# A change to a kernel

A Trainium2 kernel in raw Bass for eight cores. Each change is traced through the code before it is run; then its result is given, and at the end why.

## The inputs

From the reference program:

~~~python
kernel_name = 'mk_macaron_d2_jaxref_1024_58c4aa'
~~~

The reference program's inputs, by name, type and shape, before any split over the cores:

~~~text
L0_attn_x: float32 [8, 2048, 1024]
L0_attn_Wq: float32 [1024, 1024]
L0_attn_Wk: float32 [1024, 1024]
L0_attn_Wv: float32 [1024, 1024]
L0_attn_Wo: float32 [1024, 1024]
L0_ffn_cn_w1: float32 [1024, 1024]
L0_ffn_cn_b1: float32 [1024]
L0_ffn_cn_w2: float32 [1024, 512]
L0_ffn_cn_b2: float32 [512]
L0_ffn_cn_w3: float32 [512, 256]
L0_ffn_cn_b3: float32 [256]
L0_ffn_cn_w4: float32 [256, 1]
L0_ffn_cn_b4: float32 [1]
L0_ffn_gc_w1: float32 [1024, 512]
L0_ffn_gc_b1: float32 [512]
L0_ffn_gc_w2: float32 [512, 256]
L0_ffn_gc_b2: float32 [256]
L0_ffn_gc_w3: float32 [256, 1]
L0_ffn_gc_b3: float32 [1]
L0_ffn_adaptive_range: float32 [1]
L1_attn_wq: float32 [1024, 1024]
L1_attn_bq: float32 [1024]
L1_attn_wk: float32 [1024, 1024]
L1_attn_bk: float32 [1024]
L1_attn_wv: float32 [1024, 1024]
L1_attn_bv: float32 [1024]
L1_attn_wo: float32 [1024, 1024]
L1_attn_bo: float32 [1024]
L1_ffn_W_fc: float32 [4096, 1024]
L1_ffn_ln_w: float32 [4096]
L1_ffn_ln_b: float32 [4096]
L1_ffn_W_proj: float32 [1024, 4096]
~~~

## The kernel

This version passes the check below. Parts that the changes do not touch are left out, as marked.

~~~python
import math
import numpy as np
import ml_dtypes
import concourse.bass as bass
import concourse.mybir as mybir
from concourse.alu_op_type import AluOpType as ALU
from concourse.bass_utils import run_bass_kernel_spmd
F32 = mybir.dt.float32
BF16 = mybir.dt.bfloat16
FP8 = mybir.dt.float8e4
AF = mybir.ActivationFunctionType
AX = mybir.AxisListType
NCORES = 8
SEQ = 2048
D = 1024
NCH = 8
HEADS = 16
HD = 64
GRP = 512
NGRP = 4
# ... lines 21 to 95 left out
class Sig:
    def __init__(self, nc, name, counts):
        self.sem = nc.alloc_semaphore(name)
# ... lines 99 to 102 left out
    def up(self, *key):
        self.n += 1
        self.new[key] = self.n
        return self.sem, 1
    def dma(self, *key):
        self.n += 16
        self.new[key] = self.n
        return self.sem, 16
    def at(self, *key):
        return 1 if self.old is None else self.old[key]
def own(inst, sig):
    inst._wait_ge(sig.sem, sig.n)
    return inst
# ... lines 116 to 119 left out
class Kern:
    def __init__(self, counts):
        nc = bass.Bass("TRN2", target_bir_lowering=False)
        self.nc = nc
        self.T, self.V, self.S, self.G, self.Q = nc.tensor, nc.vector, nc.scalar, nc.gpsimd, nc.sync
# ... lines 125 to 128 left out
        names = ["rg", "a1c", "a1cs0", "a1cs1", "a1xs0", "a1xs1", "a1xs2", "a1xs3", "a1xl0", "a1xl1", "a1xl2", "a1xl3", "a1x",
                 "a1wo", "a1rw", "a1pj", "a1sq", "a1ro", "a1rt", "a1nb", "a1nba", "a1sc", "a1exp", "a1msk", "a1pv",
                 "a1ln", "a1rr", "a1cp", "a1ov", "lx_b", "lx_sq", "lx_st", "lx_row", "lx_var", "lx_inv", "lx_n",
                 "f0w_cn1", "f0w_cn2", "f0w_cn3", "f0w_gc1t", "f0w_gc2t", "f0wrep", "f0xl0", "f0xl1", "f0xl2", "f0xl3",
                 "f0fl0", "f0fl1", "f0fl2", "f0fl3", "f0st0", "f0st1", "f0st2", "f0st3", "f0gx", "f0gmm", "f0gt", "f0gf",
                 "f0uv", "f0u", "f0v", "f0h1", "f0h2mm", "f0h2", "f0h3mm", "f0h3", "f0zmm", "f0th", "f0row", "f0r", "f0b",
# ... lines 135 to 141 stand in the diff
            self.sigs[n] = Sig(nc, n, counts)
# ... lines 143 to 147 left out
    def declare_io(self):
# ... lines 149 to 152 left out
        T("xT", [D, SEQ])
        d["y"] = nc.dram_tensor("y", [D, SEQ], F32, kind="ExternalOutput")
# ... lines 155 to 163 left out
        d["xs_a"] = nc.dram_tensor("xs_a", [D, SEQ], F32, kind="Internal")
        d["xs_b"] = nc.dram_tensor("xs_b", [D, SEQ], F32, kind="Internal")
        d["lnxs"] = nc.dram_tensor("lnxs", [D, SEQ], BF16, kind="Internal")
        d["wfcq_d"] = nc.dram_tensor("wfcq_d", [D, 4096], FP8, kind="Internal")
        d["wprq_d"] = nc.dram_tensor("wprq_d", [4096, D], FP8, kind="Internal")
        for k, v in make_consts().items():
            d[k] = nc.inline_tensor(v, k)
    def alloc(self):
        nc = self.nc
        self.off = (int(nc.sbuf_base) + 31) // 32 * 32
        self.sb = {}
        so = {}
        def at(name, shape, dtype, off=None):
            nbytes = int(np.prod(shape[1:])) * {BF16: 2, FP8: 1, F32: 4}[dtype]
            if off is None:
                off = self.off
                self.off = off + ((nbytes + 31) // 32) * 32
            self.sb[name] = nc.alloc_sbuf_tensor_at(name, list(shape), dtype, offset=off).ap()
            so[name] = off
# ... lines 183 to 213 left out
        r1 = self.off
        K = 1024
# ... lines 216 to 219 left out
        at("f0xb", [128, NCH, GRP], BF16, off=r1 + 88 * K)
        at("f0xsq", [128, NCH, GRP], BF16, off=r1 + 56 * K)
        at("cn1", [128, NCH, D], BF16, off=r1 + 96 * K)
        at("cn1n", [128, 4, D], BF16, off=r1 + 112 * K)
        at("cn2", [128, NCH, 512], BF16, off=r1 + 120 * K)
        at("cn3", [128, 4, 256], BF16, off=r1 + 128 * K)
        for i in range(2):
            at(f"f0pre{i}", [128, 2, GRP], BF16, off=r1 + (130 + 2 * i) * K)
            at(f"f0h1b{i}", [128, NCH, GRP], BF16, off=r1 + (150 + 8 * i) * K)
            at(f"f0h2b{i}", [128, 4, GRP], BF16, off=r1 + (166 + 4 * i) * K)
# ... lines 230 to 235 stand in the diff
        at("gc1t", [128, NCH, 512], BF16, off=r1 + 174 * K)
# ... lines 237 to 246 left out
        at("f0gh2", [128, 2], BF16, off=o + 1216)
# ... lines 248 to 255 stand in the diff
        at("a0wk", [128, NCH, D], BF16, off=r1 + 112 * K)
        at("a0P", [128, 16, GRP], BF16, off=r1 + 96 * K)
# ... lines 258 to 266 stand in the diff
        at("gacc", [128, 64], F32, off=r1 + 168 * K)
# ... lines 268 to 270 left out
        at("a0xb", [128, NCH, GRP], BF16, off=r1 + 176 * K)
        at("a0xsq", [128, NCH, GRP], BF16, off=r1 + 184 * K)
# ... lines 273 to 294 stand in the diff
        for i in range(2):
# ... lines 296 to 298 left out
        at("a1xn", [128, NCH, GRP], BF16, off=r1 + 152 * K)
# ... lines 300 to 307 stand in the diff
        at("a1qsq1", [128, GRP], BF16, off=r1 + 150 * K)
# ... lines 309 to 317 left out
    def sp_init(self):
        s, Q, sb, d = self.s, self.Q, self.sb, self.d
        for src, t in CONSTS:
            Q.dma_start(sb[t], d[src].ap()).then_inc(*s["cld"].dma(t))
        Q.dma_start(sb["bvst"], d["l1bv"].ap()).then_inc(*s["cld"].dma("all"))
        Q.wait_ge(s["bvcast"].sem, s["bvcast"].at())
    def dve_init(self):
        s, V, sb = self.s, self.V, self.sb
# ... lines 326 to 328 left out
        bv = sb["srow"].bitcast(BF16)[0:1, 0:D]
# ... lines 330 to 333 left out
    def pe_init(self):
        s, T, sb = self.s, self.T, self.sb
        T.wait_ge(s["bvcast"].sem, s["bvcast"].at())
        T.wait_ge(s["cld"].sem, s["cld"].at("all"))
        bv = sb["srow"].bitcast(BF16)[0:1, 0:D]
        for ng in range(2):
            T.matmul(self.pbig[:, ng * 512:(ng + 1) * 512], sb["ones_row"], bv[:, ng * 512:(ng + 1) * 512],
# ... lines 341 to 347 stand in the diff
        if call == "a":
# ... lines 349 to 352 left out
        gs = sb["gsc"]
        V.tensor_scalar(sb["f0s"][:, 0:1], gs[:, 0:1], 0.5, None, ALU.mult).then_inc(*s["f0wrep"].up(call, 4))
        V.tensor_scalar(sb["f0s"][:, 1:2], gs[:, 1:2], 0.5, None, ALU.mult).then_inc(*s["f0wrep"].up(call, 5))
        V.tensor_scalar(sb["f0s"][:, 2:3], gs[:, 2:3], 0.3, None, ALU.mult).then_inc(*s["f0wrep"].up(call, 6))
        V.tensor_scalar(sb["f0s"][:, 3:4], gs[:, 2:3], -0.7, 0.1, ALU.mult, ALU.add).then_inc(*s["f0wrep"].up(call, 7))
        V.wait_ge(s["f0w_cn1"].sem, s["f0w_cn1"].at(call))
# ... lines 359 to 374 stand in the diff
            elif t < 3:
                Q.wait_ge(s["f0pre"].sem, s["f0pre"].at(call, 9, 3))
            else:
                Q.wait_ge(s["f0pre"].sem, s["f0pre"].at(call, 11, 3))
            Q.dma_start(self.sb[f"f0fx{t}"], src[:, :, t * GRP:(t + 1) * GRP]).then_inc(*s[f"f0fl{t}"].dma(call))
        for t in range(NGRP):
            Q.wait_ge(s["f0fin"].sem, s["f0fin"].at(call, t, 3))
            Q.dma_start(dst[:, :, t * GRP:(t + 1) * GRP], self.sb[f"f0fx{t}"]).then_inc(*s[f"f0st{t}"].dma(call))
        for t in range(NGRP):
            Q.wait_ge(s[f"f0st{t}"].sem, s[f"f0st{t}"].at(call))
    def pe_f0_xst(self, call, t):
        s, T, sb = self.s, self.T, self.sb
        T.wait_ge(s["lx_b"].sem, s["lx_b"].at(call, t))
# ... lines 388 to 396 left out
    def pe_f0_uv(self, call, t, m):
        s, T, sb, pbig = self.s, self.T, self.sb, self.pbig
        xn = sb["xn"][:, :, t * GRP:(t + 1) * GRP]
# ... lines 400 to 402 left out
            T.wait_ge(s["lx_n"].sem, s["lx_n"].at(call, t, 3))
            if t == 0:
                T.wait_ge(s["f0w_cn1"].sem, s["f0w_cn1"].at(call))
# ... lines 406 to 423 left out
        s, T, sb = self.s, self.T, self.sb
# ... lines 425 to 442 left out
        s, T, sb = self.s, self.T, self.sb
# ... lines 444 to 458 left out
        s, T, sb = self.s, self.T, self.sb
# ... lines 460 to 470 left out
        s, T, sb = self.s, self.T, self.sb
# ... lines 472 to 522 left out
        s, S, sb = self.s, self.S, self.sb
        S.wait_ge(s["lx_b"].sem, s["lx_b"].at(call, t))
# ... lines 525 to 529 left out
        s, S, sb = self.s, self.S, self.sb
# ... lines 531 to 534 left out
        s, S, sb, pbig = self.s, self.S, self.sb, self.pbig
# ... lines 536 to 542 left out
        s, S, sb = self.s, self.S, self.sb
# ... lines 544 to 546 left out
            S.wait_ge(s["f0pre"].sem, s["f0pre"].at(call, i, m // 2))
# ... lines 548 to 550 left out
        s, S, sb = self.s, self.S, self.sb
# ... lines 552 to 556 left out
        s, S, sb = self.s, self.S, self.sb
# ... lines 558 to 561 left out
                S.wait_ge(s["lx_n"].sem, s["lx_n"].at(call, 3, 3))
        S.wait_ge(s["f0h3mm"].sem, s["f0h3mm"].at(call, i, m))
        S.activation(sb["f0h3b"][:, m, :], self.f0_bank(i, "h3", m), AF.Gelu, bias=sb["bias_cn3"][:, m:m + 1]).then_inc(*s["f0h3"].up(call, i, m))
    def act_f0_th(self, call, i):
        s, S, sb = self.s, self.S, self.sb
# ... lines 567 to 572 left out
        dst = sb["f0be"][:, t, :] if cyc == 0 else sb["tmpa"]
        S.activation(dst, self.pb[7], AF.Tanh, bias=sb["f0s"][:, 0:1], scale=0.5).then_inc(*s["f0th"].up(call, i))
    def act_f0_gc(self, call, k):
        s, S, sb = self.s, self.S, self.sb
# ... lines 577 to 642 left out
    def dve_f0_cast(self, call, t):
        s, V, sb = self.s, self.V, self.sb
        V.wait_ge(s[f"f0xl{t}"].sem, s[f"f0xl{t}"].at(call))
# ... lines 646 to 652 stand in the diff
        if t:
            V.wait_ge(s["lx_n"].sem, s["lx_n"].at(call, t - 1, 3))
        V.tensor_scalar(sb["tmpb"], self.pb[6], 1.0 / D, None, ALU.mult).then_inc(*s["lx_row"].up(call, t, "mu"))
        own(V.tensor_tensor(sb["tmpa"], sb["tmpb"], sb["tmpb"], ALU.mult), s["lx_row"]).then_inc(*s["lx_row"].up(call, t, "sq"))
# ... lines 657 to 663 stand in the diff
        m22 = sb["m2b"].unsqueeze(1).to_broadcast([128, 2, GRP])
        for k in range(4):
            V.tensor_tensor(xn[:, 2 * k:2 * k + 2, :], xt[:, 2 * k:2 * k + 2, :], inv2, ALU.mult).then_inc(*s["lx_n"].up(call, t, "x", k))
        V.wait_ge(s["lx_n"].sem, s["lx_n"].n)
        for k in range(4):
            V.tensor_tensor(xn[:, 2 * k:2 * k + 2, :], xn[:, 2 * k:2 * k + 2, :], m22, ALU.subtract).then_inc(*s["lx_n"].up(call, t, k))
        own(V.reduce_sum(sb["f0gp"][:, t, :], xn, AX.X), s["lx_n"]).then_inc(*s["f0gx"].up(call, t))
    def dve_f0_u(self, call, t, m):
        s, V, sb = self.s, self.V, self.sb
# ... lines 673 to 675 left out
        s, V, sb = self.s, self.V, self.sb
# ... lines 677 to 682 left out
        s, V, sb = self.s, self.V, self.sb
# ... lines 684 to 690 left out
        s, V, sb = self.s, self.V, self.sb
# ... lines 692 to 698 left out
        V.wait_ge(s["f0pre"].sem, s["f0pre"].n)
# ... lines 700 to 715 left out
        s, V, sb = self.s, self.V, self.sb
# ... lines 717 to 720 left out
            V.wait_ge(s["f0pre"].sem, s["f0pre"].n)
# ... lines 722 to 728 left out
        s, V, sb = self.s, self.V, self.sb
# ... lines 730 to 739 left out
            own(V.tensor_tensor(pre, pre, U[:, ks, :], ALU.add), b).then_inc(*s["f0pre"].up(call, i, k))
        else:
            if k:
                V.wait_ge(s["f0pre"].sem, s["f0pre"].n)
            V.tensor_tensor(tmp, U[:, ks, :], a2, ALU.mult).then_inc(*b.up(call, i, k, 1))
            own(V.tensor_tensor(pre, pre, tmp, ALU.add), b).then_inc(*s["f0pre"].up(call, i, k))
    def dve_f0_final(self, call, t):
        s, V, sb = self.s, self.V, self.sb
        xn, x, f = sb["xn"][:, :, t * GRP:(t + 1) * GRP], sb[f"f0fx{t}"], s["f0y"]
        V.wait_ge(s["f0row"].sem, s["f0row"].at(call, 8 + t))
        V.wait_ge(s["f0pre"].sem, s["f0pre"].n)
# ... lines 751 to 767 left out
    def dve_ffn0(self, call):
        s, V = self.s, self.V
# ... lines 770 to 808 left out
        self.dve_f0_final(call, 2)
# ... lines 810 to 826 stand in the diff
                Q.wait_ge(s["qout"].sem, s["qout"].at(n - 5))
            k = self.q_slot(n)
            Q.dma_start(sb[f"qst{k}"], self.q_src(n)).then_inc(*s[f"qld{k}"].dma(n))
# ... lines 830 to 833 left out
    def q_src(self, n):
        w, c, m0 = self.q_piece(n)
        return self.d[("wfcT", "wprT")[w]].rearrange("(c p) m -> p c m", p=128)[:, c, m0:m0 + 1024]
# ... lines 837 to 839 left out
    def pool_a0_weights(self, names):
        s, G, sb, d = self.s, self.G, self.sb, self.d
        for w in names:
            G.dma_start(sb["a0w" + w], d["l0w" + w].rearrange("(c p) m -> p c m", p=128)).then_inc(*s["a0w" + w].dma())
    def pool_a0_early(self):
# ... lines 845 to 853 stand in the diff
        for t in range(NGRP):
            if t == 0:
                G.wait_ge(s["a0gev"].sem, s["a0gev"].at("v", 15))
            else:
                G.wait_ge(s["a0st"].sem, s["a0st"].at(t - 1))
            G.dma_start(sb["a0xr"], src[:, :, t * GRP:(t + 1) * GRP]).then_inc(*s["a0xr"].dma(t))
# ... lines 860 to 876 stand in the diff
        s, T, sb = self.s, self.T, self.sb
        T.wait_ge(s["lx_b"].sem, s["lx_b"].at(t))
        if t:
            T.wait_ge(s["lx_var"].sem, s["lx_var"].at(t - 1))
        for c in range(NCH):
            T.matmul(self.pb[6], sb["ones_sq"], sb["a0xb"][:, c, :], start=(c == 0), stop=(c == 7))
# ... lines 883 to 896 left out
        s, T, sb = self.s, self.T, self.sb
# ... lines 898 to 908 left out
        s, T, sb = self.s, self.T, self.sb
        T.wait_ge(s["lx_n"].sem, s["lx_n"].at(t, 3))
# ... lines 911 to 918 left out
        s, T, sb = self.s, self.T, self.sb
# ... lines 920 to 929 left out
        s, T, sb = self.s, self.T, self.sb
# ... lines 931 to 940 left out
        s, T, sb = self.s, self.T, self.sb
# ... lines 942 to 954 left out
        s, T, sb = self.s, self.T, self.sb
# ... lines 956 to 978 left out
        s, T, sb = self.s, self.T, self.sb
# ... lines 980 to 1003 left out
        s, S, sb = self.s, self.S, self.sb
        S.wait_ge(s["lx_b"].sem, s["lx_b"].at(t))
# ... lines 1006 to 1010 left out
        s, S, sb = self.s, self.S, self.sb
# ... lines 1012 to 1015 left out
        s, S = self.s, self.S
        n = self.a0n["S"]
        self.a0n["S"] += 1
        S.wait_ge(s["a0mm"].sem, s["a0mm"].at(*key))
        S.activation(dst, self.a0_ring(n), AF.Copy).then_inc(*s["a0gev"].up(*key))
    def act_a0_absload(self, n):
        s, S = self.s, self.S
        S.dma_start(self.sb[f"qst{n % 3}"], self.q_src(n)).then_inc(*s[f"qla{n % 3}"].dma(n))
    def act_a0_abs(self):
        s, S, sb = self.s, self.S, self.sb
# ... lines 1026 to 1030 left out
            S.wait_ge(s["qabs"].sem, s["qabs"].at(n - 1))
# ... lines 1032 to 1038 left out
        s, S, sb = self.s, self.S, self.sb
# ... lines 1040 to 1054 left out
        sb = self.sb
# ... lines 1056 to 1061 left out
        s, S, sb = self.s, self.S, self.sb
# ... lines 1063 to 1067 left out
        s, S, sb = self.s, self.S, self.sb
# ... lines 1069 to 1074 left out
    def act_a0(self):
        s, S, sb = self.s, self.S, self.sb
# ... lines 1077 to 1080 left out
        self.act_a0_xsq(2)
        self.act_a0_xinv(2)
# ... lines 1083 to 1093 stand in the diff
                self.act_a0_abs()
# ... lines 1095 to 1100 stand in the diff
            if t + 1 < NGRP:
                self.act_a0_q(t + 1)
                self.act_a0_v(t + 1)
# ... lines 1104 to 1114 stand in the diff
        if t:
            V.wait_ge(s["lx_n"].sem, s["lx_n"].at(t - 1, 3))
        V.tensor_scalar(sb["tmpb"], self.pb[6], 1.0 / D, None, ALU.mult).then_inc(*s["lx_row"].up(t, "mu"))
        own(V.tensor_tensor(sb["tmpa"], sb["tmpb"], sb["tmpb"], ALU.mult), s["lx_row"]).then_inc(*s["lx_row"].up(t, "sq"))
# ... lines 1119 to 1125 stand in the diff
        m22 = sb["m2b"].unsqueeze(1).to_broadcast([128, 2, GRP])
        for k in range(4):
            V.tensor_tensor(xn[:, 2 * k:2 * k + 2, :], xt[:, 2 * k:2 * k + 2, :], inv2, ALU.mult).then_inc(*s["lx_n"].up(t, "x", k))
        V.wait_ge(s["lx_n"].sem, s["lx_n"].n)
        for k in range(4):
            V.tensor_tensor(xn[:, 2 * k:2 * k + 2, :], xn[:, 2 * k:2 * k + 2, :], m22, ALU.subtract).then_inc(*s["lx_n"].up(t, k))
    def dve_a0_norm(self, t):
        s, V, sb = self.s, self.V, self.sb
# ... lines 1134 to 1137 left out
    def dve_a0_mask(self, t):
        s, V, sb = self.s, self.V, self.sb
        for j in range(4):
# ... lines 1141 to 1143 left out
            if kc == 0:
                V.wait_ge(s["a0tri"].sem, s["a0tri"].at())
            V.tensor_tensor(blk, blk, sb["tri"], ALU.mult).then_inc(*s["a0msk"].up(t, j))
    def dve_a0_out(self, t):
        s, V, sb = self.s, self.V, self.sb
# ... lines 1149 to 1153 left out
        for m in range(NCH):
            V.wait_ge(s["a0pv"].sem, s["a0pv"].at(t, m))
# ... lines 1156 to 1158 left out
            if m == 0:
                V.wait_ge(s["a0xr"].sem, s["a0xr"].at(t))
            own(V.tensor_tensor(sb["a0xr"][:, m, :], sb["a0xr"][:, m, :], sb["tmpb"], ALU.add), s["a0ov"]).then_inc(*s["a0res"].up(t, m))
# ... lines 1162 to 1165 left out
    def dve_quant(self, count):
        s, V, sb = self.s, self.V, self.sb
        for n in range(self.a0n["V"], self.a0n["V"] + count):
            w = self.q_piece(n)[0]
            thr, nthr = sb["scal"][:, 1 + 2 * w:2 + 2 * w], sb["scal"][:, 2 + 2 * w:3 + 2 * w]
# ... lines 1171 to 1180 stand in the diff
        s, V, sb = self.s, self.V, self.sb
        f, q = s["qfin"], sb["qt8"]
        V.wait_ge(s["qabs"].sem, s["qabs"].at(32 * w + 31))
# ... lines 1184 to 1187 left out
        V.tensor_scalar(sb["scal"][:, 1 + 2 * w:2 + 2 * w], q[:, 2 + w:3 + w], 0.5, None, ALU.mult).then_inc(*f.up("thr", w))
        V.tensor_scalar(sb["scal"][:, 2 + 2 * w:3 + 2 * w], q[:, 2 + w:3 + w], -0.5, None, ALU.mult).then_inc(*f.up("neg", w))
        V.wait_ge(f.sem, f.n)
    def dve_a0(self):
        self.dve_a0_cast(0)
        for t in range(NGRP):
# ... lines 1194 to 1216 left out
    def sp_a1(self):
        s, Q, sb, d = self.s, self.Q, self.sb, self.d
# ... lines 1219 to 1235 left out
        for m in range(4):
            Q.wait_ge(s[f"a1xs{m}"].sem, s[f"a1xs{m}"].at(NGRP - 1, m + 4))
    def sp_a1_xload(self, t, m, now=False):
        s, Q = self.s, self.Q
# ... lines 1240 to 1245 left out
        Q.dma_start(self.sb[f"a1xr{m % 4}"], self.d["xs_b"].rearrange("(c p) t -> p c t", p=128)[:, m, t * GRP:(t + 1) * GRP]).then_inc(*s[f"a1xl{m % 4}"].dma(t, m))
    def pool_a1(self):
        s, G, sb, d = self.s, self.G, self.sb, self.d
        def xload(t):
            G.wait_ge(s["a1pj"].sem, s["a1pj"].at(t - 1, "v", 7))
            G.dma_start(sb["a1xn"], d["xs_b"].rearrange("(c p) t -> p c t", p=128)[:, :, t * GRP:(t + 1) * GRP]).then_inc(*s["a1x"].dma(t))
        for m in range(NCH):
            G.dma_start(sb[f"a1wo{m}"], d["l1wo"].rearrange("(c p) m -> p c m", p=128)[:, :, m * 128:(m + 1) * 128]).then_inc(*s["a1wo"].dma(m))
        for t in range(1, NGRP):
            xload(t)
        G.wait_ge(s["a1pj"].sem, s["a1pj"].at(NGRP - 1, "v", 7))
        self.f1_wfc(G, "b")
    def pool_a1_early(self):
# ... lines 1259 to 1265 stand in the diff
        for w in "kv":
            G.dma_start(sb["a1w" + w], d["l1w" + w].rearrange("(c p) m -> p c m", p=128)).then_inc(*s["a0w" + w].dma("a1"))
    def pe_a1_ring(self, sig, *key):
# ... lines 1269 to 1273 left out
        self.a1last["ring", n % 2] = sig, key
        return self.pb[6 + n % 2]
    def pe_a1_pair(self, sig, *key):
# ... lines 1277 to 1289 left out
        s, T, sb = self.s, self.T, self.sb
        w = "q" if b < 8 else "k"
        if b == 0:
            T.wait_ge(s["lx_n"].sem, s["lx_n"].at("a1", t, 3))
# ... lines 1294 to 1300 left out
        s, T, sb = self.s, self.T, self.sb
# ... lines 1302 to 1308 left out
    def pe_a1_step(self, t, k):
        s, T, sb = self.s, self.T, self.sb
        xn = sb["a1xn"]
# ... lines 1312 to 1334 left out
                T.wait_ge(s["a0wv"].sem, s["a0wv"].at("a1"))
# ... lines 1336 to 1345 left out
        s, T, sb = self.s, self.T, self.sb
# ... lines 1347 to 1350 left out
            T.wait_ge(s["a1wo"].sem, s["a1wo"].at(7))
# ... lines 1352 to 1356 left out
        s, T, sb = self.s, self.T, self.sb
# ... lines 1358 to 1368 left out
        s, T, sb = self.s, self.T, self.sb
# ... lines 1370 to 1403 left out
        s, S, sb = self.s, self.S, self.sb
# ... lines 1405 to 1429 left out
    def act_a1_exp(self, i):
        s, S, sb = self.s, self.S, self.sb
# ... lines 1432 to 1436 left out
        src = self.a1_pair(i).rearrange("p (h q) -> p h q", h=2)[:, :, o:GRP]
        S.activation(sb[f"a1P{i % 4}"][:, :, o:GRP], src, AF.Exp, bias=sb["a1neg"][:, t % 2, p:p + 1], scale=0.125).then_inc(*s["a1exp"].up(i))
    def act_a1_ln(self, i):
        s, S, sb = self.s, self.S, self.sb
# ... lines 1441 to 1445 left out
        s, S, sb = self.s, self.S, self.sb
# ... lines 1447 to 1464 left out
    def dve_a1_step(self, t, k):
        s, V, sb = self.s, self.V, self.sb
        xn, x = sb["a1xn"], s["lx_n"]
# ... lines 1468 to 1486 left out
        if 4 <= k < 20:
            b = k - 4
            m = b % 8
            raw, dst = sb[f"a1raw{b % 2}"], self.a1_roped(t, b)
# ... lines 1491 to 1537 left out
        s, V, sb = self.s, self.V, self.sb
# ... lines 1539 to 1544 left out
        s, V, sb = self.s, self.V, self.sb
# ... lines 1546 to 1553 left out
        s, V, sb = self.s, self.V, self.sb
# ... lines 1555 to 1559 left out
        s, V, sb = self.s, self.V, self.sb
# ... lines 1561 to 1563 left out
    def dve_a1(self):
        s, V, sb = self.s, self.V, self.sb
# ... lines 1566 to 1585 left out
        for m in range(NCH):
            self.dve_a1_wo(NGRP - 1, m)
    def sp_ffn1(self, call):
        s, Q, sb, d = self.s, self.Q, self.sb, self.d
        dst = d["xs_b"] if call == "a" else d["y"]
        def load(t):
# ... lines 1592 to 1600 stand in the diff
            Q.wait_ge(s["f1ep"].sem, s["f1ep"].at(call, t, NCH - 1))
            Q.dma_start(dst.rearrange("(c p) t -> p c t", p=128)[:, :, t * GRP:(t + 1) * GRP], sb[f"xt{t % 2}"]).then_inc(*s[f"f1st{t % 2}"].dma(call, t))
            if t + 2 < NGRP:
                load(t + 2)
        for t in (NGRP - 2, NGRP - 1):
            Q.wait_ge(s[f"f1st{t % 2}"].sem, s[f"f1st{t % 2}"].at(call, t))
    def f1_wfc(self, e, call):
        s, sb, d = self.s, self.sb, self.d
        for k in range(4):
            ks = slice(k * 1024, (k + 1) * 1024)
            e.dma_start(sb["wfcq"][:, :, ks], d["wfcq_d"].rearrange("(c p) m -> p c m", p=128)[:, :, ks]).then_inc(*s[f"f1wf{k}{call}"].dma())
    def pe_ffn1_cols(self):
        s, T, sb = self.s, self.T, self.sb
        T.wait_ge(s["f1wp"].sem, s["f1wp"].at("a"))
        T.wait_ge(s["cwsplit"].sem, s["cwsplit"].at("all"))
        for m in range(NCH):
            for c in range(32):
                i = T.matmul(self.pb[6][:, m * 4:m * 4 + 4], sb["wprq"][:, c, m * 128:(m + 1) * 128], sb["wcols"][:, c, :],
                             start=(c == 0), stop=(c == 31))
        i.then_inc(*s["cwmm"].up())
    def dve_ffn1_split(self):
        s, V, sb = self.s, self.V, self.sb
        for j, w in ((0, "lnw"), (2, "lnb")):
            V.tensor_copy(sb["wcols"][:, :, j], sb[w]).then_inc(*s["cwsplit"].up(w))
            own(V.tensor_tensor(sb["wcols"][:, :, j + 1], sb[w], sb["wcols"][:, :, j], ALU.subtract), s["cwsplit"]).then_inc(*s["cwsplit"].up(w, 1))
        s["cwsplit"].new[("all",)] = s["cwsplit"].n
    def dve_ffn1_cols(self):
        s, V, sb = self.s, self.V, self.sb
# ... lines 1629 to 1632 left out
        own(V.tensor_tensor(sb["ncw"], sb["ncw"], cols[:, :, 1], ALU.subtract), s["cwev"]).then_inc(*s["cwev"].up(2))
        own(V.scalar_tensor_tensor(sb["hcb"], cols[:, :, 3], 0.5, sb["hcb"], ALU.mult, ALU.add), s["cwev"]).then_inc(*s["cwev"].up(3))
    def pe_ffn1_xstat(self, call, t):
        s, T, sb = self.s, self.T, self.sb
        T.wait_ge(s["lx_b"].sem, s["lx_b"].at("f1" + call, t))
# ... lines 1638 to 1647 left out
        s, T, sb, pbig = self.s, self.T, self.sb, self.pbig
# ... lines 1649 to 1680 left out
                        T.wait_ge(s["f1gs"].sem, s["f1gs"].at(call, t, c // 2))
# ... lines 1682 to 1684 left out
                    T.wait_ge(s["f1accq"].sem, s["f1accq"].at(call, t, 15))
# ... lines 1686 to 1693 left out
        s, S, sb = self.s, self.S, self.sb
        if k == 0:
            S.wait_ge(s["lx_b"].sem, s["lx_b"].at("f1" + call, t))
# ... lines 1697 to 1700 left out
        s, S, sb = self.s, self.S, self.sb
# ... lines 1702 to 1704 left out
    def act_ffn1(self, call):
        s, S, sb, pbig = self.s, self.S, self.sb, self.pbig
# ... lines 1707 to 1710 left out
        def square(t, p):
            if p >= 4:
                S.wait_ge(s["f1accq"].sem, s["f1accq"].at(call, t, p - 4))
            elif t:
                S.wait_ge(s["f1accq"].sem, s["f1accq"].at(call, t - 1, 12 + p))
            S.wait_ge(s["f1g"].sem, s["f1g"].at(call, t, 2 * p + 1))
            S.activation(sb[f"gsq{p % 4}"], sb[f"g{p % 4}"], AF.Square).then_inc(*s["f1q"].up(call, t, p))
        for t in range(NGRP):
            for p in range(16):
                if p >= 4:
                    S.wait_ge(s["f1accs"].sem, s["f1accs"].at(call, t, p - 4))
                    S.wait_ge(s["f1q"].sem, s["f1q"].at(call, t, p - 4))
                elif t:
                    S.wait_ge(s["f1accs"].sem, s["f1accs"].at(call, t - 1, 12 + p))
                    S.wait_ge(s["f1q"].sem, s["f1q"].at(call, t - 1, 12 + p))
# ... lines 1726 to 1731 left out
                if t + 1 < NGRP and p >= 12:
                    self.act_ffn1_xsq(call, t + 1, p - 12)
            square(t, 15)
            if t + 1 < NGRP:
                self.act_ffn1_xinv(call, t + 1)
            S.wait_ge(s["f1hvar"].sem, s["f1hvar"].at(call, t))
            S.activation(sb["hinv"], sb["hinv"], AF.Ln, bias=sb["scal"][:, 0:1]).then_inc(*s["f1xact"].up(call, t, "h"))
# ... lines 1739 to 1745 stand in the diff
        V.tensor_copy(sb["xb"], sb[f"xt{t % 2}"]).then_inc(*s["lx_b"].up("f1" + call, t))
    def dve_ffn1_xrows(self, call, t):
        s, V, sb = self.s, self.V, self.sb
        V.wait_ge(s["lx_st"].sem, s["lx_st"].at("f1" + call, t))
        if t:
            V.wait_ge(s["f1ln"].sem, s["f1ln"].at(call, t - 1, 3))
        V.tensor_scalar(sb["tmpb"], self.pb[4], 1.0 / D, None, ALU.mult).then_inc(*s["lx_row"].up("f1" + call, t, "mu"))
        own(V.tensor_tensor(sb["tmpa"], sb["tmpb"], sb["tmpb"], ALU.mult), s["lx_row"]).then_inc(*s["lx_row"].up("f1" + call, t, "sq"))
        own(V.scalar_tensor_tensor(sb["tmpa"], self.pb[5], 1.0 / D, sb["tmpa"], ALU.mult, ALU.subtract), s["lx_row"]).then_inc(*s["lx_var"].up("f1" + call, t))
    def dve_ffn1_lnx(self, call, t):
        s, V, sb = self.s, self.V, self.sb
        lnx, xb = sb[f"lnx{t % 2}"], sb["xb"]
        V.wait_ge(s["lx_inv"].sem, s["lx_inv"].at("f1" + call, t))
        V.tensor_tensor(sb["m2b"], sb["tmpb"], sb["invb"], ALU.mult).then_inc(*s["lx_row"].up("f1" + call, t, "m2"))
        if t >= 2:
            V.wait_ge(s["f1fc"].sem, s["f1fc"].at(call, t - 2, 31))
        V.wait_ge(s["lx_row"].sem, s["lx_row"].at("f1" + call, t, "m2"))
        for k in range(4):
            for c in (2 * k, 2 * k + 1):
                i = V.tensor_tensor(lnx[:, c, :], xb[:, c, :], sb["invb"], ALU.mult)
            i.then_inc(*s["lx_row"].up("f1" + call, t, "x", k))
        V.wait_ge(s["lx_row"].sem, s["lx_row"].n)
        for k in range(4):
            for c in (2 * k, 2 * k + 1):
                i = V.tensor_tensor(lnx[:, c, :], lnx[:, c, :], sb["m2b"], ALU.subtract)
            i.then_inc(*s["f1ln"].up(call, t, k))
    def dve_ffn1(self, call):
        s, V, sb, pbig = self.s, self.V, self.sb, self.pbig
# ... lines 1774 to 1776 left out
            self.dve_ffn1_split()
        self.dve_ffn1_xrows(call, 0)
        self.dve_ffn1_lnx(call, 0)
        for t in range(NGRP):
            xt = sb[f"xt{t % 2}"]
            for p in range(16):
                g, gq = sb[f"g{p % 4}"], sb[f"gsq{p % 4}"]
                V.wait_ge(s["f1g"].sem, s["f1g"].at(call, t, 2 * p + 1))
                if p == 0 and t:
                    V.wait_ge(s["f1pr"].sem, s["f1pr"].at(call, t - 1, 7))
                for j in range(2):
                    i = V.tensor_scalar(sb["gs"][:, 2 * p + j, :], g[:, j, :], sb["lnw"][:, 2 * p + j:2 * p + j + 1], None, ALU.mult)
                i.then_inc(*s["f1gs"].up(call, t, p))
                if p == 0:
                    if t:
                        V.wait_ge(s["f1hst"].sem, s["f1hst"].at(call, t - 1))
                    V.tensor_copy(sb["accs"], g).then_inc(*s["f1accs"].up(call, t, p))
                else:
                    own(V.tensor_tensor(sb["accs"], sb["accs"], g, ALU.add), s["f1accs"]).then_inc(*s["f1accs"].up(call, t, p))
                V.wait_ge(s["f1q"].sem, s["f1q"].at(call, t, p))
                if p == 0:
                    V.tensor_copy(sb["accq"], gq).then_inc(*s["f1accq"].up(call, t, p))
                else:
                    own(V.tensor_tensor(sb["accq"], sb["accq"], gq, ALU.add), s["f1accq"]).then_inc(*s["f1accq"].up(call, t, p))
# ... lines 1801 to 1809 left out
            V.tensor_scalar(sb["hmu"], self.pb[4], 1.0 / 4096.0, None, ALU.mult).then_inc(*s["f1hrow"].up(call, t, "mu"))
            own(V.tensor_tensor(sb["hinv"], sb["hmu"], sb["hmu"], ALU.mult), s["f1hrow"]).then_inc(*s["f1hrow"].up(call, t, "sq"))
            own(V.scalar_tensor_tensor(sb["hinv"], self.pb[5], 1.0 / 4096.0, sb["hinv"], ALU.mult, ALU.subtract),
                s["f1hrow"]).then_inc(*s["f1hvar"].up(call, t))
            for m in range(NCH):
                V.wait_ge(s["f1pr"].sem, s["f1pr"].at(call, t, m))
                i = V.scalar_tensor_tensor(sb["ep1"], sb["hmu"], sb["ncw"][:, m:m + 1], prb[m % 3], ALU.mult, ALU.add)
# ... lines 1817 to 1879 left out
    def pool(self):
        G = self.G
        for ph in self.order:
            if ph == "ffn0a":
                self.pool_ffn0_weights("a")
# ... lines 1885 to 1890 stand in the diff
                self.pool_a1_early()
            elif ph == "attn1":
                self.pool_a1()
            self.fence(G, ph)
# ... lines 1895 to 1928 left out
~~~

## The check

Each version is built for the chip and then run in the instruction-level simulator with its race detector on. The run must end, and the outputs must be finite and agree with the reference within bounds. A version can fail by a data race, a semaphore race, a deadlock, NaN or inf, wrong values, a read of memory that it has not written, or a refusal by the build. The simulator fills memory that was never written with NaN and refuses most reads of bytes that still belong to an earlier tile.

## Change 1, to the kernel above

~~~diff
--- before.py
+++ after.py
@@ -135,7 +135,7 @@
                  "f0pre", "f0y", "f0fin", "phase", "cld", "qfin", "qfinmm", "qlt", "qout", "f1ln", "f1fc", "f1g", "f1q",
                  "f1gs", "f1accs", "f1accq", "f1hst", "f1hrow", "f1hvar", "f1hinv", "f1pr", "f1t1", "f1t2", "f1ep", "cwsplit",
                  "cwmm", "cwev", "f1wf0a", "f1wf1a", "f1wf2a", "f1wf3a", "f1wf0b", "f1wf1b", "f1wf2b", "f1wf3b", "f1wp", "f1xact", "bvcast", "bvmm", "bvev", "qld0",
-                 "qld1", "qld2", "qld3", "qld4", "qla0", "qla1", "qla2", "qst0", "qst1", "qabs", "a0tri", "a0wq", "a0wk", "a0wv", "a0wo", "a0xr", "a0st",
+                 "qld1", "qld2", "qld3", "qld4", "qla0", "qla1", "qla2", "qst0", "qst1", "qst2", "qst3", "qabs", "a0tri", "a0wq", "a0wk", "a0wv", "a0wo", "a0xr", "a0st",
                  "a0mm", "a0gev", "a0qsq", "a0nmm", "a0mx", "a0nba", "a0nb", "a0sc", "a0exp", "a0msk", "a0sum", "a0rec",
                  "a0pv", "a0ov", "a0res", "f1x0", "f1x1", "f1st0", "f1st1", "eps"]
         for n in names:
@@ -230,6 +230,7 @@
         at("gc2t", [128, 4, 256], BF16, off=r1 + 130 * K)
         at("f0xtA", [128, NCH, GRP], F32, off=r1 + 134 * K)
         at("f0xtB", [128, NCH, GRP], F32, off=r1 + 158 * K)
+        at("f0xtC", [128, NCH, GRP], F32, off=r1 + 64 * K)
         for i, o in enumerate((134, 32, 64, 48)):
             at(f"f0fx{i}", [128, NCH, GRP], F32, off=r1 + o * K)
         at("f0al", [128, 4, GRP], F32, off=r1 + 174 * K)
@@ -248,8 +249,8 @@
         at("f0s", [128, 16], F32, off=o + 1248)
         at("f0tmp", [128, 2, GRP], BF16, off=o + 2048)
         at("v_tm", [128, 16, D], BF16, off=r1 + 32 * K)
-        at("a0wv", [128, NCH, D], BF16, off=r1 + 32 * K)
-        at("a0wo", [128, NCH, D], BF16, off=r1 + 48 * K)
+        at("a0wv", [128, NCH, D], BF16, off=r1 + 96 * K)
+        at("a0wo", [128, NCH, D], BF16, off=r1 + 112 * K)
         at("a0G", [128, NCH, D], BF16, off=r1 + 80 * K)
         at("a0Wvo", [128, NCH, D], BF16, off=r1 + 64 * K)
         at("a0wq", [128, NCH, D], BF16, off=r1 + 96 * K)
@@ -258,9 +259,9 @@
         at("a0xr", [128, NCH, GRP], F32, off=r1 + 112 * K)
         for i in range(2):
             at(f"a0qp{i}", [128, NCH, GRP], BF16, off=r1 + (128 + 8 * i) * K)
-            at(f"a0xt{i}", [128, NCH, GRP], F32, off=r1 + (144 + 16 * i) * K)
             at(f"qlt{i}", [128, 1024], BF16, off=r1 + (160 + 2 * i) * K)
             at(f"qout{i}", [128, 1024], FP8, off=r1 + (164 + i) * K)
+            at(f"qout{2 + i}", [128, 1024], FP8, off=r1 + (174 + i) * K)
         for i, o in enumerate((144, 148, 152, 156, 170)):
             at(f"qst{i}", [128, 1024], F32, off=r1 + o * K)
         at("a0junk", [128, 1024], BF16, off=r1 + 166 * K)
@@ -273,22 +274,22 @@
         at("a0qs", [128, NCH, GRP], BF16, off=r1 + 184 * K)
         for i in range(2):
             at(f"lnx{i}", [128, NCH, GRP], BF16, off=r1 + 8 * i * K)
-            at(f"xt{i}", [128, NCH, GRP], F32, off=r1 + (120 + 16 * i) * K)
-        at("xb", [128, NCH, GRP], BF16, off=r1 + 16 * K)
-        at("wprq", [128, 32, D], FP8, off=r1 + 24 * K)
-        at("gs", [128, 32, GRP], BF16, off=r1 + 56 * K)
+            at(f"xt{i}", [128, NCH, GRP], F32, off=r1 + (134 - 16 * i) * K)
+        at("wprq", [128, 32, D], FP8, off=r1 + 16 * K)
+        at("gs", [128, 32, GRP], BF16, off=r1 + 48 * K)
         at("wcols", [128, 32, 4], BF16, off=so["a1tri"])
-        at("wfcq", [128, NCH, 4096], FP8, off=r1 + 88 * K)
+        at("wfcq", [128, NCH, 4096], FP8, off=r1 + 80 * K)
         for i in range(4):
-            at(f"g{i}", [128, 2, GRP], BF16, off=r1 + (152 + 2 * i) * K)
-            at(f"gsq{i}", [128, 2, GRP], BF16, off=r1 + (160 + 2 * i) * K)
-        at("accs", [128, 2, GRP], F32, off=r1 + 168 * K)
-        at("accq", [128, 2, GRP], F32, off=r1 + 172 * K)
-        for i, n in enumerate(("hmu", "hinv", "ep1", "ep2")):
-            at(n, [128, GRP], F32, off=r1 + (176 + 2 * i) * K)
-        at("xsq", [128, NCH, GRP], BF16, off=r1 + 184 * K)
+            at(f"g{i}", [128, 2, GRP], BF16, off=r1 + (150 + 2 * i) * K)
+            at(f"gsq{i}", [128, 2, GRP], BF16, off=r1 + (158 + 2 * i) * K)
+        at("accs", [128, 2, GRP], F32, off=r1 + 166 * K)
+        at("accq", [128, 2, GRP], F32, off=r1 + 170 * K)
+        for n, o in (("hmu", 112), ("hinv", 114), ("ep1", 116), ("ep2", 190)):
+            at(n, [128, GRP], F32, off=r1 + o * K)
+        at("xb", [128, NCH, GRP], BF16, off=r1 + 174 * K)
+        at("xsq", [128, NCH, GRP], BF16, off=r1 + 182 * K)
         at("bvst", [1, D], F32, off=r1)
-        for w, o in (("q", 0), ("k", 88), ("v", 104)):
+        for w, o in (("q", 0), ("k", 80), ("v", 96)):
             at("a1w" + w, [128, NCH, D], BF16, off=r1 + o * K)
         at("a1k", [128, NCH, SEQ], BF16, off=r1 + 16 * K)
         at("a1v", [128, 16, D], BF16, off=r1 + 48 * K)
@@ -300,8 +301,8 @@
         for i in range(4):
             at(f"a1xr{i}", [128, GRP], F32, off=r1 + (160 + 2 * i) * K)
             at(f"a1P{i}", [128, 2, GRP], BF16, off=r1 + (174 + 2 * i) * K)
-        for i, o in enumerate((80, 82, 84, 86, 120, 122, 124, 126)):
-            at(f"a1wo{i}", [128, NCH, 128], BF16, off=r1 + o * K)
+        for i in range(NCH):
+            at(f"a1wo{i}", [128, NCH, 128], BF16, off=r1 + (112 + 2 * i) * K)
         at("a1pvc", [128, GRP], F32, off=r1 + 188 * K)
         at("a1t2", [128, GRP], BF16, off=r1 + 190 * K)
         at("a1qsq0", [128, GRP], BF16, off=r1 + 191 * K)
@@ -341,7 +342,7 @@
                      start=True, stop=True).then_inc(*s["bvmm"].up(ng))
     def pool_ffn0_weights(self, call):
         s, G, sb, d = self.s, self.G, self.sb, self.d
-        for w, t in (("cn_w1", "cn1"), ("cn_w2", "cn2"), ("cn_w3", "cn3"), ("gc_w1", "gc1t"), ("gc_w2", "gc2t")):
+        for w, t in (("cn_w1", "cn1"),) * (call == "a") + (("cn_w2", "cn2"), ("cn_w3", "cn3"), ("gc_w1", "gc1t"), ("gc_w2", "gc2t")):
             G.dma_start(sb[t], d[w].rearrange("(c p) m -> p c m", p=128)).then_inc(*s["f0w_" + t].dma(call))
     def dve_ffn0_weights(self, call):
         s, V, sb = self.s, self.V, self.sb
@@ -359,16 +360,20 @@
         V.tensor_scalar(sb["cn1n"], sb["cn1"][:, 2:6, :], -1.0, None, ALU.mult).then_inc(*s["f0wrep"].up(call, "neg"))
     def f0_src(self, call):
         return self.d["xT"] if call == "a" else self.d["xs_b"]
-    def f0_xt(self, t):
+    def f0_xt(self, call, t):
+        if t == 0 and call == "b":
+            return self.sb["f0xtC"]
         return self.sb["f0xtB" if t == 1 else "f0xtA"]
     def sp_ffn0(self, call):
         s, Q, d = self.s, self.Q, self.d
         src = self.f0_src(call).rearrange("(c p) t -> p c t", p=128)
         dst = d["xs_a"].rearrange("(c p) t -> p c t", p=128)
         for t in range(NGRP):
-            if t >= 2:
+            if call == "b" and t == 0:
+                continue
+            if t == 3 or t == 2 and call == "a":
                 Q.wait_ge(s["lx_n"].sem, s["lx_n"].at(call, 0 if t == 2 else 2, "x", 3))
-            Q.dma_start(self.f0_xt(t), src[:, :, t * GRP:(t + 1) * GRP]).then_inc(*s[f"f0xl{t}"].dma(call))
+            Q.dma_start(self.f0_xt(call, t), src[:, :, t * GRP:(t + 1) * GRP]).then_inc(*s[f"f0xl{t}"].dma(call))
         for t in range(NGRP):
             if t == 0:
                 Q.wait_ge(s["lx_n"].sem, s["lx_n"].at(call, 3, "x", 3))
@@ -646,7 +651,7 @@
         if t:
             V.wait_ge(s["lx_st"].sem, s["lx_st"].at(call, t - 1))
             V.wait_ge(s["lx_sq"].sem, s["lx_sq"].at(call, t - 1, 3))
-        V.tensor_copy(sb["f0xb"], self.f0_xt(t)).then_inc(*s["lx_b"].up(call, t))
+        V.tensor_copy(sb["f0xb"], self.f0_xt(call, t)).then_inc(*s["lx_b"].up(call, t))
     def dve_f0_rows_ln(self, call, t):
         s, V, sb = self.s, self.V, self.sb
         V.wait_ge(s["lx_st"].sem, s["lx_st"].at(call, t))
@@ -657,7 +662,7 @@
         own(V.scalar_tensor_tensor(sb["tmpa"], self.pb[7], 1.0 / D, sb["tmpa"], ALU.mult, ALU.subtract), s["lx_row"]).then_inc(*s["lx_var"].up(call, t))
     def dve_f0_xn(self, call, t):
         s, V, sb = self.s, self.V, self.sb
-        xn, xt = sb["xn"][:, :, t * GRP:(t + 1) * GRP], self.f0_xt(t)
+        xn, xt = sb["xn"][:, :, t * GRP:(t + 1) * GRP], self.f0_xt(call, t)
         V.wait_ge(s["lx_inv"].sem, s["lx_inv"].at(call, t))
         V.tensor_tensor(sb["m2b"], sb["tmpb"], sb["invb"], ALU.mult).then_inc(*s["lx_n"].up(call, t, "m2"))
         inv2 = sb["invb"].unsqueeze(1).to_broadcast([128, 2, GRP])
@@ -810,17 +815,14 @@
         self.dve_f0_final(call, 3)
     def sp_a0(self):
         s, Q, sb, d = self.s, self.Q, self.sb, self.d
-        src = d["xs_a"].rearrange("(c p) t -> p c t", p=128)
-        for t in range(NGRP):
-            if t >= 2:
-                Q.wait_ge(s["lx_n"].sem, s["lx_n"].at(t - 2, "x", 3))
-            Q.dma_start(sb[f"a0xt{t % 2}"], src[:, :, t * GRP:(t + 1) * GRP]).then_inc(*s[f"f0xl{t}"].dma())
-        Q.wait_ge(s["lx_n"].sem, s["lx_n"].at(2, "x", 3))
-        Q.wait_ge(s["lx_n"].sem, s["lx_n"].at(3, "x", 3))
         Q.dma_start(sb["tri"], d["tri"].ap()).then_inc(*s["a0tri"].dma())
         for n in range(64, 128):
             if n == 96:
                 Q.wait_ge(s["qabs"].sem, s["qabs"].at(63))
+            if n == 112:
+                Q.wait_ge(s["a0mm"].sem, s["a0mm"].at("vt", 3, 7))
+                Q.wait_ge(s["a0st"].sem, s["a0st"].at(0))
+                Q.dma_start(sb["f0xtC"], d["xs_b"].rearrange("(c p) t -> p c t", p=128)[:, :, 0:GRP]).then_inc(*s["f0xl0"].dma("b"))
             if 66 <= n < 96:
                 Q.wait_ge(s["qout"].sem, s["qout"].at(n - 2))
             elif n >= 99:
@@ -845,9 +847,10 @@
         s, G = self.s, self.G
         G.wait_ge(s["f0h2mm"].sem, s["f0h2mm"].at("a", 11, 3))
         self.pool_a0_weights("qk")
+        G.wait_ge(s["a0mm"].sem, s["a0mm"].at("g", 15))
+        self.pool_a0_weights("vo")
     def pool_a0(self):
         s, G, sb, d = self.s, self.G, self.sb, self.d
-        self.pool_a0_weights("vo")
         src = d["xs_a"].rearrange("(c p) t -> p c t", p=128)
         dst = d["xs_b"].rearrange("(c p) t -> p c t", p=128)
         n = 64
@@ -860,17 +863,20 @@
             for k in range(self.q_share(t)):
                 w, c, m0 = self.q_piece(n)
                 G.wait_ge(s["qout"].sem, s["qout"].at(n))
-                G.dma_start(d[("wfcq_d", "wprq_d")[w]].rearrange("(c p) m -> p c m", p=128)[:, c, m0:m0 + 1024], sb[f"qout{n % 2}"]).then_inc(*s[f"qst{n % 2}"].dma(n))
+                G.dma_start(d[("wfcq_d", "wprq_d")[w]].rearrange("(c p) m -> p c m", p=128)[:, c, m0:m0 + 1024], sb[f"qout{n % 4}"]).then_inc(*s[f"qst{n % 4}"].dma(n))
                 n += 1
+            if t == 3:
+                G.wait_ge(s["a0pv"].sem, s["a0pv"].at(3, 7))
+                G.dma_start(sb["cn1"], d["cn_w1"].rearrange("(c p) m -> p c m", p=128)).then_inc(*s["f0w_cn1"].dma("b"))
             G.wait_ge(s["a0res"].sem, s["a0res"].at(t, 7))
             G.dma_start(dst[:, :, t * GRP:(t + 1) * GRP], sb["a0xr"]).then_inc(*s["a0st"].dma(t))
         for n in range(n, 128):
             w, c, m0 = self.q_piece(n)
             G.wait_ge(s["qout"].sem, s["qout"].at(n))
-            G.dma_start(d[("wfcq_d", "wprq_d")[w]].rearrange("(c p) m -> p c m", p=128)[:, c, m0:m0 + 1024], sb[f"qout{n % 2}"]).then_inc(*s[f"qst{n % 2}"].dma(n))
+            G.dma_start(d[("wfcq_d", "wprq_d")[w]].rearrange("(c p) m -> p c m", p=128)[:, c, m0:m0 + 1024], sb[f"qout{n % 4}"]).then_inc(*s[f"qst{n % 4}"].dma(n))
         G.wait_ge(s["a0st"].sem, s["a0st"].at(3))
-        for n in (126, 127):
-            G.wait_ge(s[f"qst{n % 2}"].sem, s[f"qst{n % 2}"].at(n))
+        for n in range(124, 128):
+            G.wait_ge(s[f"qst{n % 4}"].sem, s[f"qst{n % 4}"].at(n))
     def q_share(self, t):
         return (13, 13, 20, 17)[t]
     def pe_a0_xst(self, t):
@@ -1083,11 +1089,10 @@
         self.act_a0_xsq(3)
         self.act_a0_q(0)
         self.act_a0_xinv(3)
+        S.wait_ge(s["lx_n"].sem, s["lx_n"].at(2, "x", 3))
         for i in range(16):
             self.act_a0_ring(sb["a0Wvo"][:, i // 2, (i % 2) * 512:(i % 2) * 512 + 512], "v", i)
             if i == 1:
-                S.wait_ge(s["lx_n"].sem, s["lx_n"].at(2, "x", 3))
-                S.wait_ge(s["lx_n"].sem, s["lx_n"].at(3, "x", 3))
                 for n in range(3):
                     self.act_a0_absload(n)
             elif i >= 2:
@@ -1095,6 +1100,7 @@
                 if i < 4:
                     self.act_a0_abs()
         self.act_a0_norm(0)
+        S.wait_ge(s["lx_n"].sem, s["lx_n"].at(3, "x", 3))
         self.act_a0_v(0)
         for t in range(NGRP):
             self.act_a0_exp(t)
@@ -1104,11 +1110,10 @@
                 self.act_a0_norm(t + 1)
     def dve_a0_cast(self, t):
         s, V, sb = self.s, self.V, self.sb
-        V.wait_ge(s[f"f0xl{t}"].sem, s[f"f0xl{t}"].at())
         if t:
             V.wait_ge(s["lx_st"].sem, s["lx_st"].at(t - 1))
             V.wait_ge(s["lx_sq"].sem, s["lx_sq"].at(t - 1, 3))
-        V.tensor_copy(sb["a0xb"], sb[f"a0xt{t % 2}"]).then_inc(*s["lx_b"].up(t))
+        V.tensor_copy(sb["a0xb"], sb[f"f0fx{t}"]).then_inc(*s["lx_b"].up(t))
     def dve_a0_ln(self, t):
         s, V, sb = self.s, self.V, self.sb
         V.wait_ge(s["lx_st"].sem, s["lx_st"].at(t))
@@ -1119,7 +1124,7 @@
         own(V.scalar_tensor_tensor(sb["tmpa"], self.pb[7], 1.0 / D, sb["tmpa"], ALU.mult, ALU.subtract), s["lx_row"]).then_inc(*s["lx_var"].up(t))
         if t + 1 < NGRP:
             self.dve_a0_cast(t + 1)
-        xn, xt = sb["xn"][:, :, t * GRP:(t + 1) * GRP], sb[f"a0xt{t % 2}"]
+        xn, xt = sb["xn"][:, :, t * GRP:(t + 1) * GRP], sb[f"f0fx{t}"]
         V.wait_ge(s["lx_inv"].sem, s["lx_inv"].at(t))
         V.tensor_tensor(sb["m2b"], sb["tmpb"], sb["invb"], ALU.mult).then_inc(*s["lx_n"].up(t, "m2"))
         inv2 = sb["invb"].unsqueeze(1).to_broadcast([128, 2, GRP])
@@ -1171,10 +1176,11 @@
             k = self.q_slot(n)
             V.wait_ge(s[f"qld{k}"].sem, s[f"qld{k}"].at(n))
             if n >= 66:
-                V.wait_ge(s[f"qst{n % 2}"].sem, s[f"qst{n % 2}"].at(n - 2))
                 V.wait_ge(s["qout"].sem, s["qout"].at(n - 2))
+            if n >= 68:
+                V.wait_ge(s[f"qst{n % 4}"].sem, s[f"qst{n % 4}"].at(n - 4))
             V.tensor_scalar(sb[f"qlt{n % 2}"], sb[f"qst{k}"], nthr, None, ALU.is_lt).then_inc(*s["qlt"].up(n))
-            own(V.scalar_tensor_tensor(sb[f"qout{n % 2}"], sb[f"qst{k}"], thr, sb[f"qlt{n % 2}"], ALU.is_gt, ALU.subtract, saturate=False),
+            own(V.scalar_tensor_tensor(sb[f"qout{n % 4}"], sb[f"qst{k}"], thr, sb[f"qlt{n % 2}"], ALU.is_gt, ALU.subtract, saturate=False),
                 s["qlt"]).then_inc(*s["qout"].up(n))
         self.a0n["V"] += count
     def dve_a0_qfin(self, w):
@@ -1259,7 +1265,7 @@
         s, G, sb, d = self.s, self.G, self.sb, self.d
         G.wait_ge(s["f1fc"].sem, s["f1fc"].at("a", 3, 31))
         G.dma_start(sb["a1wq"], d["l1wq"].rearrange("(c p) m -> p c m", p=128)).then_inc(*s["a0wq"].dma("a1"))
-        for sig in ("f1gs", "f1accs", "f1q"):
+        for sig in ("f1gs", "f1accs", "f1accq"):
             G.wait_ge(s[sig].sem, s[sig].at("a", 3, 15))
         G.wait_ge(s["f1st0"].sem, s["f1st0"].at("a", 0))
         G.dma_start(sb["a1xn"], d["xs_b"].rearrange("(c p) t -> p c t", p=128)[:, :, 0:GRP]).then_inc(*s["a1x"].dma(0))
@@ -1592,9 +1598,8 @@
             if t >= 2:
                 Q.wait_ge(s[f"f1st{t % 2}"].sem, s[f"f1st{t % 2}"].at(call, t - 2))
             Q.dma_start(sb[f"xt{t % 2}"], d["xs_a"].rearrange("(c p) t -> p c t", p=128)[:, :, t * GRP:(t + 1) * GRP]).then_inc(*s[f"f1x{t % 2}"].dma(call, t))
-        load(0)
-        if call == "a":
-            self.f1_wfc(Q, call)
+        if call == "b":
+            load(0)
         Q.dma_start(sb["wprq"], d["wprq_d"].rearrange("(c p) m -> p c m", p=128)).then_inc(*s["f1wp"].dma(call))
         load(1)
         for t in range(NGRP):
@@ -1739,7 +1744,8 @@
             own(S.activation(sb["hinv"], sb["hinv"], AF.Exp, scale=-0.5, bias=sb["scal"][:, 6:7]), s["f1xact"]).then_inc(*s["f1hinv"].up(call, t))
     def dve_ffn1_cast(self, call, t):
         s, V, sb = self.s, self.V, self.sb
-        V.wait_ge(s[f"f1x{t % 2}"].sem, s[f"f1x{t % 2}"].at(call, t))
+        if t or call == "b":
+            V.wait_ge(s[f"f1x{t % 2}"].sem, s[f"f1x{t % 2}"].at(call, t))
         if t:
             V.wait_ge(s["lx_st"].sem, s["lx_st"].at("f1" + call, t - 1))
             V.wait_ge(s["f1ln"].sem, s["f1ln"].at(call, t - 1, 3))
@@ -1885,6 +1891,8 @@
                 self.pool_a0_early()
             elif ph == "ffn0b":
                 self.pool_ffn0_weights("b")
+                G.wait_ge(self.s["f0pre"].sem, self.s["f0pre"].at("b", 11, 3))
+                self.f1_wfc(G, "a")
             elif ph == "attn0":
                 self.pool_a0()
             elif ph == "ffn1a":
~~~

### Trace

1. The hunks, in order.
   - Semaphores qst2 and qst3 are added.
   - f0xtC is added at r1+64K.
   - a0wv and a0wo move to 96K and 112K.
   - a0xt goes; qout2 and qout3 come at 174K and 175K.
   - The ffn1 buffers and the a1wk, a1wv and a1wo buffers move.
   - cn1 for call b, and the group-0 load for call b, leave ffn0.
   - sp_a0 loses its xs_a loads and gains the f0xtC load.
   - pool_a0_early takes the "vo" loads.
   - pool_a0 gets a ring of four qout slots and loads cn1.
   - act_a0 waits move.
   - dve_a0 reads f0fx{t}.
   - pool_a1_early waits on f1accq instead of f1q.
   - ffn1 "a" reuses xt0 without a load.
   - wfcq "a" is loaded in ffn0b by the Pool queue.

2. Semaphores. The names list comes to about 151, below the 256 the Trainium skill gives per core. The sb names qst0..4 and the semaphore names qst0..3 live in different dicts. Space does not grow.

3. f0fx as attention input: who writes it before dve_a0_cast? dve_f0_final works on f0fx{t}. SP waits f0fin(call, t, 3), stores from f0fx{t}, then waits every f0st before its fence. The cast follows the phase fence, whose body is left out. The extents are fx0 134-150K, fx1 32-48K, fx2 64-80K, fx3 48-64K.

4. What overwrites them in attn0?
   - a0Wvo (64-80K) hits fx2. ACT now waits lx_n(2,"x",3) before ring i=0, and that is the last read of fx2.
   - v_tm (32-64K) hits fx1 and fx3. The wait on lx_n(3,"x",3) stands before act_a0_v(0), and DVE order covers group 1.
   - a0qp0 (128-136K) hits fx0 at 134K. PE's projection waits lx_n(t,3) for t=0, after the read.
   - qst0 and qst1 (144-152K) are loaded by absload at i=1, behind the lx_n(2) wait.
   - SP's pieces before n=96 have no slot wait for 64 and 65. With absload on n%3, they would use slots 3 and 4 (156-160K and 170-174K), outside fx0. q_slot itself is left out.
   Each overwrite has a wait.

5. Do the moved ACT waits deadlock? act_a0_xinv(3) precedes them, and its input lx_var(3) comes from DVE after group 2's products. Group 3's products then need only lx_inv(3), which ACT has issued. No loop arises.

6. "vo" in pool_a0_early: `G.wait_ge(s["a0mm"].sem, s["a0mm"].at("g", 15))` stands in the ffn0a branch, before G's fence. Does PE issue "g" before that fence? If "g" ran in attn0 and the fence counts Pool, all engines would stop. PE's bodies are left out, but act_a0 gives evidence. Before `act_a0_xsq(2)` it has only lines 1077-1080, four lines, which must hold xsq and xinv for groups 0 and 1. A sixteen-fold ring loop for "g" needs two more lines, and the later printed part drains only "v". act_a0_ring is the printed drain for this ring, so "g" points to the ffn0a tail, which also fits the early "qk" load. The wait then lies inside its own phase. The deciding lines are unseen, and this remains the main doubt.

7. Bytes of wv and wo. They replace wq and wk after the last "g" matmul, whose completion the wait covers. a0P (96-112K) is written by exp(0), issued after ACT drained "v" 15, so wv has been read. a0xr (112-128K) waits a0gev("v",15).

8. qout ring: piece n uses n%4. DVE waits qst{n%4}.at(n-4) from n=68. Piece 64 uses slot 0 with no earlier user; piece 68 waits for piece 64's store, value 16; piece 127 (slot 3) waits for piece 123. qlt still has two slots, and qout.at(n-2) covers its reader. At most one store per semaphore is in flight, since the next is issued only after qout(n), itself behind that wait. The final loop waits 124 to 127. Bytes 174-176K lay under the old a0xt1; hidden lines 268-270 could place something there, but nothing printed for attn0 does.

9. f0xtC load at n=112. It waits a0mm("vt",3,7), the last reader of a0Wvo by eight pieces per group, and a0st(0)=16, group 0 of xs_b landed; store 1 cannot overlap, since xr(1) waits a0st(0). Can SP block what it awaits? Shares 13, 13, 20 finish at piece 109, so pieces from 112 are quantised at t=3, while act_a0_v(3) is drained in the t=2 trip. No cycle. In ffn0b f0xl0.at("b") is 32, since dma() of attn0 has gone with its wait.

10. ffn0b loads. t=0 is skipped, t=1 goes to f0xtB, t=2 to f0xtA with no earlier user in this phase, and t=3 waits lx_n("b",2,"x",3). For f0xtC against later U/V writes, pe_f0_uv waits lx_n(call,t,3), after the group's products. f0fx2 at 64K waits f0pre 9,3.

11. cn1 for "b" (96-112K): G waits a0pv(3,7), the last PV product over a0P, then increments f0w_cn1 from 16 to 32. pool_ffn0_weights("b") multiplies its first tuple by False and skips it, so the key exists once.

12. wfcq "a" (80-112K) is loaded after f0pre("b",11,3). Are cn1 and the U/V bytes still read? The pre sums are the last consumers of U and V; f0fx3 over 48-64K already relies on the same event. cn1's uv products and its cn1n copy feed those sums. wfcq_d was complete by G's qst waits in attn0.

13. ffn1 map: lnx 0-16, wprq 16-48, gs 48-80, wfcq 80-112, hmu/hinv/ep1 112-118, xt1 118-134, xt0 134-150, g 150-158, gsq 158-166, accs 166-170, accq 170-174, xb 174-182, xsq 182-190, ep2 190-192. These are disjoint. xt0 equals f0fx0's bytes and shape, holding ffn0b's group 0; SP's store waits and the fence precede its cast. f1x0 counts group 2 as 16 in "a", consistent with the missing load.

14. pool_a1_early: a1xn (152-160K) now covers g1..g3 and gsq0. f1accq(3,15) is DVE's last read of gsq and itself waits f1q(3,15), so ACT's g reads are covered; f1gs and f1accs cover DVE's. a1wk and a1wv (80-112K) follow f1fc(3,31). a1wo (112-128K) follows the fence; wfcq "b" covers only wk and wv, after the last v projection.

15. Every overlap found has a wait ahead of it. The riskiest access is the early "vo" load; its own line closes the memory side, and act_a0's line count speaks against a fence deadlock. The forecast is a pass, with deadlock as the residual risk.

Verdict before the run: it passes the check (chance of passing: 75 in 100).

### Result

The version read memory that it had not written, or went out of bounds.

~~~text
RuntimeError: Attempt to read data for sbuf tensor xt0_152 (id: 115) accessed memory that's potentially conflicting with
  - f0fx0_103 (line 181, 
~~~

## Trying a fix

The message, cut after "line 181,", says that a read through xt0_152 met bytes belonging to f0fx0_103. Both names are separate tensors placed at r1+134K with the same shape and dtype. In ffn0b the group-0 result is written through `f0fx0`. The change moved `xt0` there and dropped `load(0)` for call "a", so `V.tensor_copy(sb["xb"], sb[f"xt{t % 2}"])` at t=0 is the first access through `xt0`, with no write through it before. Order and bytes are right; the owner is not. A repair can carry the data under one tensor. Redirecting only the cast would likely leave the residual epilogue, and perhaps SP's store of group 0, to settle separately, so the name is aliased once in `alloc`. Other handed-over buffers, `f0xtC`, `cn1`, `wfcq` and `f0fx{t}` in attn0, are written and read under one name.

~~~diff
--- before.py
+++ after.py
@@ -275,5 +275,6 @@
         for i in range(2):
             at(f"lnx{i}", [128, NCH, GRP], BF16, off=r1 + 8 * i * K)
-            at(f"xt{i}", [128, NCH, GRP], F32, off=r1 + (134 - 16 * i) * K)
+        self.sb["xt0"] = self.sb["f0fx0"]
+        at("xt1", [128, NCH, GRP], F32, off=r1 + 118 * K)
         at("wprq", [128, 32, D], FP8, off=r1 + 16 * K)
         at("gs", [128, 32, GRP], BF16, off=r1 + 48 * K)
~~~

Every use of `sb["xt0"]`, printed or not, now reaches the tensor that ffn0b wrote, so the cast, epilogue and store of group 0 find its own bytes. Offsets, sizes and semaphore counts stay as they were, and later loads write that tensor whole before it is read. The alias itself brings little risk. A left-out line that needs `so["xt0"]` would break the build. The rest of ffn1 and attn1, which the first fault may have hidden, weighs more. Chance of passing: 82 in 100.

The patched version passed the check.

The run confirms that one name for the group-0 buffer clears the refusal, and that no second fault lay behind it; the patched version was not run on a chip. The patch only quiets the check: offsets, sizes, instructions and waits stay the same, with no order added. It gives up no overlap and keeps the dropped load. Restoring `load(0)` for call "a" would also give `xt0` a writer, but would undo that reuse.

## Why change 1 failed

The simulator keeps ownership by tensor, as the check's text has it: "refuses most reads of bytes that still belong to an earlier tile". Before the change `load(0)` ran for both calls, so `xt0` had its own writer, and the cast waited for it.

A chip addresses bytes, not names, and the printed store wait and the phase fence, whose body is left out, precede the read. Only the checker appears to object.

The trace in hindsight. Step 13 went wrong: "xt0 equals f0fx0's bytes and shape, holding ffn0b's group 0". It took equal bytes as enough, though the stated check and the printed lines showed that the reader changes the name. Step 3 asked the right question of `f0fx{t}`, and there the reader keeps the writer's name; step 13 did not ask it. Step 15 then named the "vo" load as the riskiest access, which was not the fault.

Step 4's slots for pieces below 96 were a supposition, since `q_slot` is not printed. Step 2's "about 151" is right: the names list is printed whole, part in the kernel and part in the diff, and with qst2 and qst3 it holds 151 names; it does not bear on the fault. The patched version keeps the early "vo" wait, so step 6's deadlock doubt did not come true in the simulator.

To carry over. When a change removes a load and reuses data left by an earlier phase at the same address, check that every later read, including stores out, uses the tensor that wrote the bytes; equal offset and shape do not satisfy this simulator.
